# A change to a kernel

A Trainium2 kernel in raw Bass. Each change is traced through the code before it is run; then its result is given, and at the end why.

## The inputs

From the reference program:

~~~python
kernel_name = 'mk_gnn_resnorm_d4_gnn_r8_0f7d98'
~~~

The reference program's inputs, by name, type and shape:

~~~text
x: float32 [6250, 128]
src: int32 [100000]
dst: int32 [100000]
edge_type_8: int32 [100000]
edge_weight: float32 [100000]
node_type_8: int32 [6250]
L0_gnn_weights: float32 [4, 128, 128]
L1_gnn_w_comp_k: float32 [8, 4]
L1_gnn_w_basis_k: float32 [4, 16384]
L1_gnn_w_comp_q: float32 [8, 4]
L1_gnn_w_basis_q: float32 [4, 16384]
L1_gnn_w_comp_v: float32 [8, 4]
L1_gnn_w_basis_v: float32 [4, 16384]
L1_gnn_w_comp_a: float32 [8, 4]
L1_gnn_w_basis_a: float32 [4, 16384]
L1_gnn_relation_pri: float32 [8, 8]
L1_gnn_relation_att: float32 [8, 8, 16, 16]
L1_gnn_relation_msg: float32 [8, 8, 16, 16]
L1_gnn_loop_weight: float32 [128, 128]
L1_gnn_bias: float32 [128]
L2_gnn_W_l: float32 [128, 128]
L2_gnn_W_r: float32 [128, 128]
L2_gnn_att: float32 [4, 32]
L2_gnn_bias: float32 [128]
L3_gnn_Wq: float32 [128, 128]
L3_gnn_bq: float32 [128]
L3_gnn_Wk: float32 [128, 128]
L3_gnn_bk: float32 [128]
L3_gnn_Wv: float32 [128, 128]
L3_gnn_bv: float32 [128]
L3_gnn_Wo: float32 [128, 128]
L3_gnn_bo: float32 [128]
~~~

## The kernel

This version passes the check below. Parts that the changes do not touch are left out, as marked.

~~~python
from contextlib import ExitStack
import concourse.bass as bass
from concourse import mybir
ALU = mybir.AluOpType
ACT = mybir.ActivationFunctionType
AX = mybir.AxisListType
F32 = mybir.dt.float32
BF16 = mybir.dt.bfloat16
I32 = mybir.dt.int32
P = 128
N = 6250
E = 100000
D = 128
NBLK = -(-N // P)
NP = NBLK * P
# ... lines 16 to 18 left out
G = 4
SLOTS = 4
EC = -(-E // (P * G * SLOTS)) * G * SLOTS
PADS = EC * P - E
EMAIN = E // P
HIS = NBLK + 1
CH = -(-((E + NBLK * (P - 1)) // P + -(-PADS // P)) // (G * SLOTS)) * G * SLOTS
NSLOT = CH * P
LEAD = 1
GROUPS = CH // G
ROUNDS = GROUPS // SLOTS
# ... lines 30 to 40 left out
def free_semaphores(nc, k):
    nc.clear_and_free_semaphores(k.semaphores)
    nc.all_engine_barrier()
    k.semaphores = []
def tools(nc, k, ctx, phase):
    def sb(name, shape, dt=F32):
        return ctx.enter_context(nc.sbuf_tensor(f"{phase}_{name}", shape, dt))
    def ps(name, shape, dt=F32):
        return ctx.enter_context(nc.psum_tensor(f"{phase}_{name}", shape, dt))
    def sem(name):
        semaphore = nc.alloc_semaphore(f"{phase}_{name}")
        k.semaphores.append(semaphore)
        return semaphore
    return sb, ps, sem
def load_blocks(nc, engine, chunk, count):
    _, regs = nc.values_load_multi_w_load_instructions(
        chunk, engines=[engine], min_val=0, max_val=NBLK - 1,
        skip_runtime_bounds_check_because="the table is clamped to the last block")
    return regs
def mark(nc, onehots, count, number):
    chunks, width = onehots.shape[1], onehots.shape[2]
    return nc.vector.tensor_tensor(
        onehots, count[:, 0:width].rearrange("p (a j) -> p a j", a=1).to_broadcast([P, chunks, width]),
        number.rearrange("p (g a) -> p g a", a=1).to_broadcast([P, chunks, width]), ALU.is_equal)
def in_rounds(engine, count, body):
    body(0, True)
    with engine.Fori(1, count) as i:
        body(i, False)
def make_constants(nc, k):
    with ExitStack() as ctx:
        sb, ps, sem = tools(nc, k, ctx, "const")
        pool_step = sem("pool_step")
        made = sem("made")
        block = ctx.enter_context(nc.Block())
# ... lines 75 to 87 left out
        def _(dve):
            dve.wait_ge(made, 1)
            nc.vector.tensor_copy(k.identb[:], k.ident[:])
            nc.vector.tensor_copy(k.countb[:], k.count[:])
def load_edges(nc, k, key, fields, rec, keys, prepare):
    with ExitStack() as ctx:
        sb, ps, sem = tools(nc, k, ctx, prepare)
# ... lines 95 to 101 left out
        block = ctx.enter_context(nc.Block())
        @block.sync
        def _(sp):
            sp.wait_ge(padded, 1)
            for n, field in enumerate([key, *fields]):
                tile = raw[:, n, :] if field.dtype == I32 else raw[:, n, :].bitcast(F32)
                sp.dma_start(tile[:, 0:EMAIN],
                             field[0:EMAIN * P].rearrange("(p c) -> p c", p=P)).then_inc(loaded, 16)
                sp.dma_start(tile[0:rest, EMAIN:EMAIN + 1],
                             field[EMAIN * P:E].rearrange("(p c) -> p c", c=1)).then_inc(loaded, 16)
        @block.vector
        def _(dve):
            nc.vector.memset(raw[:, 1:, EMAIN:], 0)
            nc.vector.memset(raw[:, 0, EMAIN:], NP).then_inc(padded, 1)
            dve.wait_ge(loaded, 32 * (len(fields) + 1))
# ... lines 117 to 119 left out
            for n in range(len(fields) + 1, 4):
                nc.vector.memset(rec[:, :, n], 0.0)
            nc.vector.tensor_single_scalar(hi[:], raw[:, 0, :], 7, ALU.arith_shift_right).then_inc(step, 1)
            nc.vector.tensor_single_scalar(lo[:], raw[:, 0, :], P - 1, ALU.bitwise_and).then_inc(step, 1)
# ... lines 124 to 130 stand in the diff
        pad = sb("pad", [P, CH, 4])
        filled = sem("filled")
        stored = sem("stored")
        block = ctx.enter_context(nc.Block())
        @block.vector
        def _(dve):
            nc.vector.memset(pad[:, :, 0:1], -1.0)
            nc.vector.memset(pad[:, :, 1:4], 0.0).then_inc(filled, 1)
        @block.sync
        def _(sp):
            sp.wait_ge(filled, 1)
            for table in tables:
                sp.dma_start(table[LEAD:LEAD + NSLOT, :].rearrange("(p c) f -> p (c f)", p=P),
                             pad[:].rearrange("p c f -> p (c f)")).then_inc(stored, 16)
                sp.dma_start(table[0:LEAD, :], pad[0:1, 0, :]).then_inc(stored, 16)
            sp.wait_ge(stored, 32 * len(tables))
def histogram(nc, k, keys, counts, name):
    with ExitStack() as ctx:
        sb, ps, sem = tools(nc, k, ctx, name)
# ... lines 150 to 153 left out
        zero = sb("zero", [P, P], BF16)
        total = ps("total", [HIS, P])
        onehots = sem("onehots")
        summed = sem("summed")
        zeroed = sem("zeroed")
        block = ctx.enter_context(nc.Block())
# ... lines 160 to 184 left out
        sb, ps, sem = tools(nc, k, ctx, name)
# ... lines 186 to 188 left out
        chunks = sb("chunks", [HIS, 1])
# ... lines 190 to 203 left out
        block = ctx.enter_context(nc.Block())
        @block.gpsimd
        def _(pool):
            nc.gpsimd.iota(chunk_no[:], [[1, CH]], base=0, channel_multiplier=0,
                           allow_small_or_imprecise_dtypes=True).then_inc(numbered, 1)
# ... lines 209 to 249 left out
        sb, ps, sem = tools(nc, k, ctx, name)
# ... lines 251 to 257 left out
        earlier = sb("earlier", [P, 2, G])
# ... lines 259 to 264 left out
        taken = sem("taken")
# ... lines 266 to 268 left out
        rows = sem("rows")
# ... lines 270 to 277 left out
        block = ctx.enter_context(nc.Block())
# ... lines 279 to 374 left out
def read_order(nc, k, table, o, breaks, ints, floats, name):
    with ExitStack() as ctx:
        sb, ps, sem = tools(nc, k, ctx, name)
# ... lines 378 to 382 left out
        fields = [(0, o.place)] + ints + floats
# ... lines 384 to 390 left out
        block = ctx.enter_context(nc.Block())
# ... lines 392 to 394 left out
        def _(sp):
            sp.dma_start(lst[:], chunk_major(LEAD)).then_inc(loaded, 16)
            sp.dma_start(prev[:], chunk_major(LEAD - 1)).then_inc(loaded, 16)
            sp.wait_ge(flagged, 2)
            sp.dma_start(breaks[0:NSLOT].rearrange("(q p e) -> p q e", q=QT, e=P), breaks_sb[:]).then_inc(stored, 16)
            sp.dma_start(breaks[NSLOT:NSLOT + P].rearrange("(a b) -> a b", a=1), end[:]).then_inc(stored, 16)
            sp.wait_ge(stored, 32)
# ... lines 402 to 420 left out
        def _(dve):
# ... lines 422 to 427 left out
            nc.vector.tensor_scalar(breaks_sb[:], starts[:], -BIG, None, ALU.mult).then_inc(flagged, 2)
            for n, (f, out) in enumerate(fields + [(None, o.begins)]):
                dve.wait_ge(turned_ok, n + 1)
                src = turned[:, 4 * (n % 2):4 * (n % 2) + QT // 4, 0:4 * TQ]
                dst = out[:, 0:CH].rearrange("p (a c) -> p a c", a=QT // 4)
                if n == 0:
                    base = o.block_base[:].rearrange("p (a c) -> p a c", a=QT // 4)
                    nc.vector.tensor_tensor(dst, src, base, ALU.subtract).then_inc(done, 1)
                else:
                    nc.vector.tensor_copy(dst, src).then_inc(done, 1)
# ... lines 438 to 459 stand in the diff
            with act.Fori(0, ROUNDS) as i:
                for s in range(SLOTS):
                    act.wait_ge(summed, i * SLOTS + s + 1)
                    nc.scalar.copy(ring[:, s, :], o.other[:, bass.ds((i * SLOTS + s) * G, G)]).then_inc(listed, 1)
        @block.gpsimd
        def _(pool):
            with pool.Fori(0, ROUNDS) as i:
                for s in range(SLOTS):
                    pool.wait_ge(listed, i * SLOTS + s + 1)
                    pool.sem_inc(running, 1)
                    for g in range(G):
                        nc.gpsimd.indirect_dma_start(rows[:, s, g, :], None, table_in,
                                                     bass.IndirectOffsetOnAxis(ap=ring[:, s, g:g + 1], axis=0),
                                                     ).then_inc(got[s], 16)
# ... lines 474 to 479 stand in the diff
                    pe.wait_ge(got[s], i * 16 * G + 16 * G)
# ... lines 481 to 516 stand in the diff
    strips = P // heads
    width = CH // strips
    length = width * P
    with ExitStack() as ctx:
        sb, ps, sem = tools(nc, k, ctx, name)
# ... lines 522 to 545 left out
        block = ctx.enter_context(nc.Block())
        @block.sync
        def _(sp):
            for s in range(strips):
                sp.dma_start(brk[s * heads:(s + 1) * heads, :],
                             breaks[s * length:(s + 1) * length + 1].rearrange("(a l) -> a l", a=1)
                             .to_broadcast([heads, length + 1])).then_inc(loaded, 16)
# ... lines 553 to 649 left out
NBD = NBLK + NBLK % 2
NPD = NBD * P
def score_pass(nc, k, o, index, table, row, head, values_at, store, spread, scores, extra, name):
    heads = D // head
    with ExitStack() as ctx:
        sb, ps, sem = tools(nc, k, ctx, name)
        rows = sb("rows", [P, SLOTS, G, row])
        ring = sb("ring", [P, SLOTS, G], I32)
        onehot = sb("onehot", [P, SLOTS, G, P], BF16)
# ... lines 659 to 666 stand in the diff
        running = sem("running")
        hot_ok = sem("hot_ok")
        turned_ok = sem("turned_ok")
# ... lines 670 to 687 stand in the diff
                for s in range(SLOTS):
                    n = i * SLOTS + s
                    b = s % 2
                    act.wait_ge(turned_ok, n + 2)
# ... lines 692 to 701 stand in the diff
                for s in range(SLOTS):
                    if store is not None and not first:
# ... lines 704 to 712 left out
        def _(sp):
            if store is not None:
# ... lines 715 to 719 left out
                for s in range(SLOTS):
                    sp.wait_ge(kept[s], 16 * ROUNDS)
        @block.tensor
        def _(pe):
            pe.sem_inc(turned_ok, 1)
            pe.sem_inc(spread_ok, 2)
            with pe.Fori(0, ROUNDS) as i:
                for s in range(SLOTS):
                    n = i * SLOTS + s
                    b = s % 2
                    blocks = load_blocks(nc, pe.engine, o.block[:, bass.ds(n * G, G)], G)
                    pe.wait_ge(hot_ok, n + 1)
                    pe.wait_ge(copied, n + 1)
                    for g in range(G):
                        last = nc.tensor.transpose(turned[:, b, g, :], onehot[:, s, g, :], k.identb[:])
# ... lines 735 to 752 stand in the diff
            def hot(n, s):
                mark(nc, onehot[:, s, :, :], k.count, o.place[:, bass.ds(n * G, G)]).then_inc(hot_ok, 1)
# ... lines 755 to 760 left out
            with dve.Fori(0, ROUNDS) as i:
                for s in range(SLOTS):
                    n = i * SLOTS + s
                    b = s % 2
                    here = bass.ds(n * G, G)
                    dve.wait_ge(spread_ok, n + 3)
# ... lines 767 to 773 stand in the diff
                        nc.vector.tensor_reduce(scores[:, here, :],
                                                pair[:, b, :, :].rearrange("p g (h f) -> p g h f", h=heads),
# ... lines 776 to 783 stand in the diff
                        nc.vector.scalar_tensor_tensor(out=flat, in0=flat, scalar=0.2, in1=flat, op0=ALU.mult,
                                                       op1=ALU.max).then_inc(d, 1)
                        dve.wait_ge(d, n * steps + 2)
                        nc.vector.tensor_tensor(flat, flat, att[:], ALU.mult).then_inc(d, 1)
                        dve.wait_ge(d, n * steps + 3)
                        nc.vector.tensor_reduce(scores[:, here, :],
                                                pair[:, b, :, :].rearrange("p g (h f) -> p g h f", h=heads),
# ... lines 791 to 797 stand in the diff
        sb, ps, sem = tools(nc, k, ctx, name)
        raised = sem("raised")
        block = ctx.enter_context(nc.Block())
        @block.scalar
        def _(act):
            for t in tensors:
                nc.scalar.activation(t[:], t[:], ACT.Exp).then_inc(raised, 1)
        @block.vector
        def _(dve):
            if begins is not None:
                dve.wait_ge(raised, len(tensors))
                t = tensors[-1]
                nc.vector.tensor_tensor(t[:], t[:], begins[:, 0:CH].rearrange("p (c a) -> p c a", a=1)
                                        .to_broadcast([P, CH, t[:].shape[2]]), ALU.mult)
def sum_pass(nc, k, o, store, weights, extras, total, name):
    extra_w = sum(t[:].shape[2] for t in extras)
    width = extra_w + (D if store is not None else 0)
    with ExitStack() as ctx:
        sb, ps, sem = tools(nc, k, ctx, name)
# ... lines 817 to 823 stand in the diff
        taken = sem("taken")
        weighed = sem("weighed")
        summed = sem("summed")
        added = sem("added")
        block = ctx.enter_context(nc.Block())
        if store is not None:
            @block.sync
            def _(sp):
                with sp.Fori(0, ROUNDS) as i:
                    for s in range(SLOTS):
                        sp.wait_ge(weighed, i * SLOTS + s + 1)
                        sp.dma_start(values[:, s, :], store[bass.ds(i * SLOTS + s, 1), :, :]
                                     .rearrange("a p f -> p (a f)")).then_inc(loaded[s], 16)
# ... lines 837 to 848 left out
        if store is not None:
            @block.gpsimd
            def _(pool):
                heads = weights[:].shape[2]
                pool.sem_inc(weighed, SLOTS)
                with pool.Fori(0, ROUNDS) as i:
                    for s in range(SLOTS):
                        pool.wait_ge(taken, i * SLOTS + s + 1)
                        pool.wait_ge(loaded[s], i * 16 + 16)
                        nc.gpsimd.tensor_tensor(
# ... lines 859 to 861 left out
                            .to_broadcast([P, G, heads, D // heads]), ALU.mult).then_inc(weighed, 1)
        @block.tensor
        def _(pe):
            pe.sem_inc(summed, SLOTS)
            with pe.Fori(0, ROUNDS) as i:
                for s in range(SLOTS):
                    n = i * SLOTS + s
                    b = s % 2
                    pe.wait_ge(hot, n + 1)
                    pe.wait_ge(taken, n + 1)
                    if store is not None:
                        pe.wait_ge(weighed, n + 1 + SLOTS)
# ... lines 874 to 880 stand in the diff
            dve.sem_inc(added, 2 * G - 1)
            nc.vector.memset(odd[:], 0.0)
            nc.vector.memset(total[:], 0.0).then_inc(added, 1)
            def add(n, b):
                blocks = load_blocks(nc, dve.engine, o.block[:, bass.ds(n * G, G)], G)
                dve.wait_ge(summed, n + SLOTS + 1)
                for g in range(G):
                    dve.wait_ge(added, n * G + g + 2 * G - 1)
                    here = (total, odd)[g % 2][:, bass.ds(blocks[g], 1), :]
                    part = sums[:, b, g // 2:g // 2 + 1, (g % 2) * width:(g % 2 + 1) * width]
                    nc.vector.tensor_tensor(here, here, part, ALU.add).then_inc(added, 1)
            def a_round(i, first):
# ... lines 893 to 900 stand in the diff
            for n in (GROUPS - 2, GROUPS - 1):
# ... lines 902 to 907 stand in the diff
    with ExitStack() as ctx:
        sb, ps, sem = tools(nc, k, ctx, name)
        rows = sb("rows", [P, SLOTS, G, row])
        ring = sb("ring", [P, SLOTS, G], I32)
        onehot = sb("onehot", [P, 2, G, P], BF16)
        onehot_f = sb("onehot_f", [P, 2, G, P])
        onehot_t = sb("onehot_t", [P, 2, G, P], BF16)
        pair = sb("pair", [P, 2, G, D])
        score = sb("score", [P, 2, G, heads])
        weight = sb("weight", [P, 2, G, heads])
        terms = sb("terms", [P, 2, G, D])
        turned = ps("turned", [P, 2, 2 * G, P], BF16)
        own = ps("own", [P, 2, G, D])
        sums = ps("sums", [P, 2, G, D])
# ... lines 922 to 928 left out
        spread_ok = sem("spread_ok")
# ... lines 930 to 932 left out
        summed = sem("summed")
        added = sem("added")
        d = sem("d")
        block = ctx.enter_context(nc.Block())
# ... lines 937 to 1009 left out
            def add(n, b, blocks, g):
                dve.wait_ge(added, n * G + g + 2 * G)
                here = total[:, bass.ds(blocks[g], 1), :]
                nc.vector.tensor_tensor(here, here, sums[:, b, g:g + 1, :], ALU.add).then_inc(added, 1)
# ... lines 1014 to 1072 left out
    count = [0]
# ... lines 1074 to 1082 left out
        sb, ps, sem = tools(nc, k, ctx, name)
# ... lines 1084 to 1087 left out
        block = ctx.enter_context(nc.Block())
        @block.sync
        def _(sp):
            for n, (_, source) in enumerate(pairs):
                sp.dma_start(w[:, n, :], source).then_inc(loaded, 16)
        @block.tensor
        def _(pe):
            pe.wait_ge(loaded, 16 * len(pairs))
            for n in range(len(pairs)):
                last = nc.tensor.transpose(turned[:, n * D:(n + 1) * D], w[:, n, :], k.ident[:])
            last.then_inc(turned_ok, 1)
        @block.vector
        def _(dve):
            dve.wait_ge(turned_ok, 1)
            for n, (out, _) in enumerate(pairs):
                nc.vector.tensor_copy(out, turned[:, n * D:(n + 1) * D])
def load_all(nc, k, pairs, name):
    with ExitStack() as ctx:
        sb, ps, sem = tools(nc, k, ctx, name)
        loaded = sem("loaded")
        block = ctx.enter_context(nc.Block())
        @block.sync
        def _(sp):
            for out, source in pairs:
                sp.dma_start(out, source).then_inc(loaded, 16)
            sp.wait_ge(loaded, 16 * len(pairs))
# ... lines 1114 to 1116 left out
    width = source.shape[2]
    with ExitStack() as ctx:
        sb, ps, sem = tools(nc, k, ctx, name)
# ... lines 1120 to 1122 left out
        block = ctx.enter_context(nc.Block())
        @block.scalar
        def _(act):
            for part in range(2):
                for n, piece in enumerate(pieces):
                    if part > 0:
                        act.wait_ge(left, n + 1)
                    nc.scalar.copy(spread[:, piece, part, at:at + width], source[:, piece, :]).then_inc(rounded, 1)
# ... lines 1131 to 1142 left out
        sb, ps, sem = tools(nc, k, ctx, name)
# ... lines 1144 to 1150 left out
        summed = sem("summed")
# ... lines 1152 to 1155 left out
        block = ctx.enter_context(nc.Block())
        spread = lambda t, n: t[:, n * PIECE:(n + 1) * PIECE].rearrange("p (b a) -> p b a", a=1).to_broadcast([P, PIECE, D])
# ... lines 1158 to 1189 left out
            def _(sp):
                full = NBLK - 1
                sp.wait_ge(scaled, PIECES)
                sp.dma_start(out[0:full * P, :].rearrange("(b p) f -> p b f", p=P), x[:, 0:full, :]).then_inc(stored, 16)
                sp.dma_start(out[full * P:N, :], x[0:TAIL, full, :]).then_inc(stored, 16)
                sp.wait_ge(stored, 32)
def polynomial(nc, k, hops, weights, name):
    with ExitStack() as ctx:
        sb, ps, sem = tools(nc, k, ctx, name)
# ... lines 1199 to 1205 left out
        own = sem("own")
# ... lines 1207 to 1209 left out
        added = sem("added")
        block = ctx.enter_context(nc.Block())
# ... lines 1212 to 1278 left out
        sb, ps, sem = tools(nc, k, ctx, name)
# ... lines 1280 to 1283 left out
        part = sb("part", [P, 2, NBD, 4 * BASES])
# ... lines 1285 to 1288 left out
        block = ctx.enter_context(nc.Block())
# ... lines 1290 to 1316 left out
        sb, ps, sem = tools(nc, k, ctx, name)
        priority = sb("priority", [P, TYPES * HEADS1])
        cleared = sem("cleared")
        loaded = sem("loaded")
        block = ctx.enter_context(nc.Block())
# ... lines 1322 to 1331 left out
        def _(sp):
            sp.dma_start(priority[:], row_on_all(pri.rearrange("t h -> (t h)"))).then_inc(loaded, 16)
            sp.wait_ge(cleared, 1)
            for source, out in ((att, att_sb), (msg, msg_sb)):
                for h in range(HEADS1):
                    sp.dma_start(out[h * head:(h + 1) * head, :, h * head:(h + 1) * head],
                                 source[:, h, :, :].rearrange("t i j -> i t j")).then_inc(loaded, 16)
# ... lines 1339 to 1348 left out
        sb, ps, sem = tools(nc, k, ctx, name)
# ... lines 1350 to 1355 left out
        rows = sb("rows", [P, 2, TYPES, 2 * D])
# ... lines 1357 to 1360 left out
        own = sem("own")
# ... lines 1362 to 1372 left out
        block = ctx.enter_context(nc.Block())
# ... lines 1374 to 1485 left out
        sb, ps, sem = tools(nc, k, ctx, name)
# ... lines 1487 to 1499 left out
        own = sem("own")
# ... lines 1501 to 1506 left out
        block = ctx.enter_context(nc.Block())
        @block.sync
        def _(sp):
            sp.dma_start(w[:].rearrange("p (b o) -> p b o", b=BASES), base.rearrange("b (i o) -> i b o", o=D)).then_inc(loaded, 16)
            sp.dma_start(wl[:], loop_w).then_inc(loaded, 16)
            sp.dma_start(bias_row[:], row_on_all(bias)).then_inc(loaded, 16)
# ... lines 1513 to 1597 left out
    width = w.shape[1]
    with ExitStack() as ctx:
        sb, ps, sem = tools(nc, k, ctx, name)
# ... lines 1601 to 1605 left out
        own = sem("own")
# ... lines 1607 to 1612 left out
        block = ctx.enter_context(nc.Block())
# ... lines 1614 to 1692 left out
        sb, ps, sem = tools(nc, k, ctx, name)
        pair = sb("pair", [P, PIECE, D])
        step = sem("step")
        block = ctx.enter_context(nc.Block())
# ... lines 1697 to 1711 left out
        sb, ps, sem = tools(nc, k, ctx, name)
# ... lines 1713 to 1718 left out
        block = ctx.enter_context(nc.Block())
        head = D // HEADS2
        @block.sync
        def _(sp):
            sp.dma_start(left[:], left_table[0:NP, :].rearrange("(b p) f -> p b f", p=P)).then_inc(loaded, 16)
            sp.dma_start(bias_row[:], row_on_all(bias)).then_inc(loaded, 16)
# ... lines 1725 to 1747 left out
        sb, ps, sem = tools(nc, k, ctx, name)
        rows = sb("rows", [P, NBLK, D + HEADS3])
# ... lines 1750 to 1753 left out
        block = ctx.enter_context(nc.Block())
# ... lines 1755 to 1766 left out
        def _(sp):
            sp.wait_ge(made, HEADS3)
            sp.dma_start(table[0:NP, D:2 * D + HEADS3].rearrange("(b p) f -> p b f", p=P), rows[:]).then_inc(stored, 16)
            sp.wait_ge(stored, 16)
def load_nodes(nc, k, x, hops, name):
    with ExitStack() as ctx:
        sb, ps, sem = tools(nc, k, ctx, name)
        cleared = sem("cleared")
        loaded = sem("loaded")
        full = NBLK - 1
        block = ctx.enter_context(nc.Block())
        @block.vector
        def _(dve):
            nc.vector.memset(k.x[:], 0.0).then_inc(cleared, 1)
# ... lines 1781 to 1791 left out
        sb, ps, sem = tools(nc, k, ctx, name)
        block = ctx.enter_context(nc.Block())
        @block.vector
        def _(dve):
            nc.vector.scalar_tensor_tensor(out=o.typed[:], in0=o.typed[:], scalar=float(NPD), in1=o.other[:],
                                           op0=ALU.mult, op1=ALU.add)
def graph_network(nc, a, out):
    k = Shared()
    k.semaphores = []
    with ExitStack() as ctx:
        def sb(name, shape, dt=F32):
            return ctx.enter_context(nc.sbuf_tensor(f"k_{name}", shape, dt))
        def dram(name, shape, dt=F32):
# ... lines 1805 to 1807 left out
        k.before = sb("before", [P, P])
        k.count = sb("count", [P, P])
# ... lines 1810 to 1813 left out
        by_src, by_dst = Order(), Order()
# ... lines 1815 to 1821 left out
        by_src.weight = sb("src_weight", [P, CH + SPARE])
        by_dst.typed = sb("dst_typed", [P, CH + SPARE], I32)
        hops = [dram(f"hops{h}", [NPD, D]) for h in range(3)]
# ... lines 1825 to 1829 left out
        row_table = dram("row_table", [NPD, 2 * D + HEADS3])
        make_constants(nc, k)
# ... lines 1832 to 1862 stand in the diff
        with ExitStack() as layer:
            scores = layer.enter_context(nc.sbuf_tensor("l1_scores", [P, CH, HEADS1], F32))
            with ExitStack() as first:
                spread = first.enter_context(nc.sbuf_tensor("l1_spread", [P, NBD, 3, D], BF16))
                with ExitStack() as dense:
                    def tmp(name, shape, dt=F32):
                        return dense.enter_context(nc.sbuf_tensor(f"l1_{name}", shape, dt))
# ... lines 1870 to 1888 left out
        with ExitStack() as layer:
            scores = layer.enter_context(nc.sbuf_tensor("l2_scores", [P, CH, HEADS2], F32))
            loops = layer.enter_context(nc.sbuf_tensor("l2_loops", [P, CH, HEADS2], F32))
            with ExitStack() as first:
                def tmp(name, shape, dt=F32):
                    return first.enter_context(nc.sbuf_tensor(f"l2_{name}", shape, dt))
# ... lines 1895 to 1924 left out
        with ExitStack() as layer:
            with ExitStack() as softmax:
                scores = softmax.enter_context(nc.sbuf_tensor("l3_scores", [P, CH, HEADS3], F32))
                with ExitStack() as first:
                    spread = first.enter_context(nc.sbuf_tensor("l3_spread_q", [P, NBD, 3, D], BF16))
                    with ExitStack() as dense:
                        def tmp(name, shape, dt=F32):
                            return dense.enter_context(nc.sbuf_tensor(f"l3_{name}", shape, dt))
# ... lines 1933 to 1946 left out
                        split_parts(nc, k, one[:], spread, 0, "l3_split_q")
                    score_pass(nc, k, by_src, by_src.other, key_table, D, D // HEADS3, 0, None, spread, scores, None,
                               "l3_score")
                maxima = softmax.enter_context(nc.sbuf_tensor("l3_maxima", [P, CH, HEADS3], F32))
# ... lines 1951 to 1957 stand in the diff
                    value_rows(nc, k, total, values, row_table, "l3_rows")
            total = layer.enter_context(nc.sbuf_tensor("l3_total", [P, NBD, D], F32))
            with ExitStack() as second:
                spread = second.enter_context(nc.sbuf_tensor("l3_spread_k", [P, NBD, 3, D], BF16))
                with ExitStack() as dense:
                    keys = dense.enter_context(nc.sbuf_tensor("l3_keys", [P, NBD, D], F32))
# ... lines 1964 to 1988 left out
~~~

## The check

Each version is built for the chip and then run in the instruction-level simulator with its race detector on. The run must end, and the outputs must be finite and agree with the reference within bounds. A version can fail by a data race, a semaphore race, a deadlock, NaN or inf, wrong values, a read of memory that it has not written, or a refusal by the build. The simulator fills memory that was never written with NaN and refuses most reads of bytes that still belong to an earlier tile.

## Change 1, to the kernel above

~~~diff
--- before.py
+++ after.py
@@ -124,7 +124,7 @@
             dve.wait_ge(step, 2)
             nc.vector.tensor_copy(keys[:, 0, 0:EC], hi[:])
             nc.vector.tensor_copy(keys[:, 1, 0:EC], lo[:])
-            nc.vector.memset(keys[:, :, EC:], 0.0)
+            nc.vector.memset(keys[:, :, EC:], -1.0)
 def prefill(nc, k, tables, name):
     with ExitStack() as ctx:
         sb, ps, sem = tools(nc, k, ctx, name)
@@ -438,22 +438,31 @@
             nc.vector.memset(o.place[:, CH:], -1.0)
             for _, out in ints + floats:
                 nc.vector.memset(out[:, CH:], 0)
-def hop(nc, k, o, table_in, table_out, name):
+def hop(nc, k, o, table_in, table_out, name, tally=None):
     with ExitStack() as ctx:
         sb, ps, sem = tools(nc, k, ctx, name)
         total = sb("total", [P, NBLK, D])
+        odd = sb("odd", [P, NBLK, D])
         rows = sb("rows", [P, SLOTS, G, D])
         ring = sb("ring", [P, SLOTS, G], I32)
-        weighted = sb("weighted", [P, 2, G, P])
+        weighted = sb("weighted", [P, SLOTS, G, P])
         sums = ps("sums", [P, 2, G, D])
         listed = sem("listed")
         got = [sem(f"got{s}") for s in range(SLOTS)]
         hot = sem("hot")
         summed = sem("summed")
         added = sem("added")
-        cleared = sem("cleared")
+        joined = sem("joined")
         stored = sem("stored")
         running = sem("running")
+        if tally is not None:
+            tally_hi = sb("tally_hi", [P, 2, G, HIS], BF16)
+            tally_lo = sb("tally_lo", [P, 2, G, P], BF16)
+            zero = sb("zero", [P, P], BF16)
+            tallies = ps("tallies", [HIS, P])
+            zeroed = sem("zeroed")
+            marked = sem("marked")
+            tallied = sem("tallied")
         block = ctx.enter_context(nc.Block())
         @block.scalar
         def _(act):
@@ -474,6 +483,10 @@
         @block.tensor
         def _(pe):
             pe.sem_inc(summed, SLOTS)
+            if tally is not None:
+                pe.sem_inc(tallied, 2)
+                pe.wait_ge(zeroed, 1)
+                nc.tensor.matmul(tallies[:], zero[:, 0:HIS], zero[:], start=True, stop=False, skip_group_check=True)
             with pe.Fori(0, ROUNDS) as i:
                 for s in range(SLOTS):
                     b = s % 2
@@ -481,36 +494,59 @@
                     pe.wait_ge(hot, i * SLOTS + s + 1)
                     pe.wait_ge(added, (i * SLOTS + s + 1) * G)
                     for g in range(G):
-                        last = nc.tensor.matmul(sums[:, b, g, :], weighted[:, b, g, :], rows[:, s, g, :],
+                        last = nc.tensor.matmul(sums[:, b, g, :], weighted[:, s, g, :], rows[:, s, g, :],
                                                 start=True, stop=True)
                     last.then_inc(summed, 1)
-        @block.vector
-        def _(dve):
-            def weigh(c, b, g):
-                return nc.vector.tensor_scalar(weighted[:, b, g, :], k.count[:], o.place[:, bass.ds(c, 1)],
-                                               o.weight[:, bass.ds(c, 1)], ALU.is_equal, ALU.mult)
+                    if tally is not None:
+                        pe.wait_ge(marked, i * SLOTS + s + 1)
+                        for g in range(G):
+                            last = nc.tensor.matmul(tallies[:], tally_hi[:, b, g, :], tally_lo[:, b, g, :], start=False,
+                                                    stop=False, skip_group_check=True)
+                        last.then_inc(tallied, 1)
+        @block.vector
+        def _(dve):
+            def weigh(n, s):
+                for g in range(G):
+                    c = bass.ds(n * G + g, 1)
+                    last = nc.vector.tensor_scalar(weighted[:, s, g, :], k.count[:], o.place[:, c], o.weight[:, c],
+                                                   ALU.is_equal, ALU.mult)
+                last.then_inc(hot, 1)
+            def add(n, b):
+                blocks = load_blocks(nc, dve.engine, o.block[:, bass.ds(n * G, G)], G)
+                dve.wait_ge(summed, n + SLOTS + 1)
+                for g in range(G):
+                    dve.wait_ge(added, n * G + g + 2 * G - 1)
+                    here = (total, odd)[g % 2][:, bass.ds(blocks[g], 1), :]
+                    nc.vector.tensor_tensor(here, here, sums[:, b, g:g + 1, :], ALU.add).then_inc(added, 1)
             dve.sem_inc(added, 2 * G - 1)
+            nc.vector.memset(odd[:], 0.0)
             nc.vector.memset(total[:], 0.0).then_inc(added, 1)
-            for g in range(G):
-                last = weigh(g, 0, g)
-            last.then_inc(hot, 1)
-            with dve.Fori(0, ROUNDS) as i:
+            if tally is not None:
+                nc.vector.memset(zero[:], 0.0).then_inc(zeroed, 1)
+            def a_round(i, first):
                 for s in range(SLOTS):
                     b = s % 2
                     n = i * SLOTS + s
-                    blocks = load_blocks(nc, dve.engine, o.block[:, bass.ds(n * G, G)], G)
-                    dve.wait_ge(summed, n + SLOTS)
-                    for g in range(G):
-                        last = weigh(n * G + G + g, 1 - b, g)
-                    last.then_inc(hot, 1)
-                    dve.wait_ge(summed, n + 1 + SLOTS)
-                    for g in range(G):
-                        dve.wait_ge(added, n * G + g + 2 * G)
-                        here = total[:, bass.ds(blocks[g], 1), :]
-                        nc.vector.tensor_tensor(here, here, sums[:, b, g:g + 1, :], ALU.add).then_inc(added, 1)
+                    dve.wait_ge(summed, n + 1)
+                    weigh(n, s)
+                    if tally is not None:
+                        dve.wait_ge(tallied, n + 1)
+                        group = bass.ds(n * G, G)
+                        mark(nc, tally_hi[:, b, :, :], k.count, tally[0][:, 0, group])
+                        mark(nc, tally_lo[:, b, :, :], k.count, tally[0][:, 1, group]).then_inc(marked, 1)
+                    if not (first and s < 2):
+                        add(n - 2, b)
+            in_rounds(dve, ROUNDS, a_round)
+            for n in (GROUPS - 2, GROUPS - 1):
+                add(n, n % 2)
+            dve.wait_ge(added, GROUPS * G + 2 * G)
+            nc.vector.tensor_tensor(total[:], total[:], odd[:], ALU.add).then_inc(joined, 1)
+            if tally is not None:
+                dve.wait_ge(tallied, GROUPS + 2)
+                nc.vector.tensor_copy(tally[1][:], tallies[:])
         @block.sync
         def _(sp):
-            sp.wait_ge(added, GROUPS * G + 2 * G)
+            sp.wait_ge(joined, 1)
             sp.dma_start(table_out.rearrange("(b p) f -> p b f", p=P), total[:]).then_inc(stored, 16)
             sp.wait_ge(stored, 16)
 def segment_maximum(nc, k, o, breaks, heads, scores, minus, keep, name):
@@ -659,8 +695,10 @@
         onehot_t = sb("onehot_t", [P, 2, G, P], BF16)
         pair = sb("pair", [P, 2, G, D])
         turned = ps("turned", [P, 2, 2 * G, P], BF16)
-        own = ps("own", [P, 2, G, D])
-        own_self = ps("own_self", [P, 2, 512]) if extra else None
+        more = heads if extra else 0
+        own = ps("own", [P, 2, 2, 512] if extra else [P, 2, 1, 512])
+        chunks = own.shape[2]
+        row_of = [(g * chunks // G, (g % (G // chunks)) * (D + more)) for g in range(G)]
         listed = sem("listed")
         got = [sem(f"got{s}") for s in range(SLOTS)]
         kept = [sem(f"kept{s}") for s in range(SLOTS)]
@@ -670,18 +708,17 @@
         copied = sem("copied")
         spread_ok = sem("spread_ok")
         scored = sem("scored")
-        self_ok = sem("self_ok")
         d = sem("d")
         steps = 3 if extra else 1
         block = ctx.enter_context(nc.Block())
+        def rows_in(b):
+            return own[:, b, :, 0:(G // chunks) * (D + more)].rearrange("p a (g f) -> p a g f", f=D + more)
         @block.scalar
         def _(act):
             def list_rows(n, s):
                 act.wait_ge(scored, n + 1)
                 nc.scalar.copy(ring[:, s, :], index[:, bass.ds(n * G, G)]).then_inc(listed, 1)
             act.sem_inc(copied, 2)
-            if extra:
-                act.sem_inc(self_ok, 2)
             for n in range(SLOTS - 1):
                 list_rows(n, n)
             with act.Fori(0, ROUNDS) as i:
@@ -692,10 +729,6 @@
                     act.wait_ge(spread_ok, n + 1)
                     nc.scalar.copy(onehot_t[:, b, :, :], turned[:, b, 0:G, :]).then_inc(copied, 1)
                     list_rows(n + SLOTS - 1, (s + SLOTS - 1) % SLOTS)
-                    if extra:
-                        act.wait_ge(spread_ok, n + 3)
-                        nc.scalar.copy(extra[1][:, bass.ds(n * G, G), :],
-                                       own_self[:, b, 0:G * heads].rearrange("p (g h) -> p g h", h=heads)).then_inc(self_ok, 1)
         @block.gpsimd
         def _(pool):
             def a_round(i, first):
@@ -735,18 +768,12 @@
                     last.then_inc(turned_ok, 1)
                     pe.wait_ge(copied, n + 3)
                     pe.wait_ge(scored, n + SLOTS - 1)
-                    if extra:
-                        pe.wait_ge(self_ok, n + 1)
                     for g in range(G):
+                        bank, at = row_of[g]
                         for part in range(3):
-                            last = nc.tensor.matmul(own[:, b, g, :], onehot_t[:, b, g, :],
-                                                    spread[:, bass.ds(blocks[g], 1), part, 0:D],
+                            last = nc.tensor.matmul(own[:, b, bank, at:at + D + more], onehot_t[:, b, g, :],
+                                                    spread[:, bass.ds(blocks[g], 1), part, 0:D + more],
                                                     start=(part == 0), stop=(part == 2))
-                        if extra:
-                            for part in range(3):
-                                last = nc.tensor.matmul(own_self[:, b, g * heads:(g + 1) * heads], onehot_t[:, b, g, :],
-                                                        spread[:, bass.ds(blocks[g], 1), part, D:D + heads],
-                                                        start=(part == 0), stop=(part == 2))
                     last.then_inc(spread_ok, 1)
         @block.vector
         def _(dve):
@@ -767,7 +794,8 @@
                     dve.wait_ge(got[s], i * 16 * G + 16 * G)
                     dve.wait_ge(scored, n + SLOTS - 1)
                     if not extra:
-                        nc.vector.tensor_tensor(pair[:, b, :, :], own[:, b, :, :], rows[:, s, :, 0:D],
+                        nc.vector.tensor_tensor(pair[:, b, :, :].rearrange("p (a g) f -> p a g f", a=chunks),
+                                                rows_in(b)[:, :, :, 0:D], rows[:, s, :, 0:D].rearrange("p (a g) f -> p a g f", a=chunks),
                                                 ALU.mult).then_inc(d, 1)
                         ahead(n, s)
                         dve.wait_ge(d, n + 1)
@@ -776,8 +804,11 @@
                                                 AX.X, ALU.add).then_inc(scored, 1)
                     else:
                         att, self_score, top = extra
-                        nc.vector.tensor_tensor(pair[:, b, :, :], own[:, b, :, :], rows[:, s, :, 0:D],
+                        nc.vector.tensor_tensor(pair[:, b, :, :].rearrange("p (a g) f -> p a g f", a=chunks),
+                                                rows_in(b)[:, :, :, 0:D], rows[:, s, :, 0:D].rearrange("p (a g) f -> p a g f", a=chunks),
                                                 ALU.add).then_inc(d, 1)
+                        nc.vector.tensor_copy(self_score[:, here, :].rearrange("p (a g) h -> p a g h", a=chunks),
+                                              rows_in(b)[:, :, :, D:D + more])
                         ahead(n, s)
                         dve.wait_ge(d, n * steps + 1)
                         flat = pair[:, b, :, :].rearrange("p g f -> p (g f)")
@@ -791,7 +822,6 @@
                                                 AX.X, ALU.add).then_inc(scored, 1)
             if extra:
                 dve.wait_ge(scored, GROUPS + SLOTS)
-                dve.wait_ge(self_ok, GROUPS + 2)
                 nc.vector.tensor_tensor(top[:, 0:CH, :], scores[:, 0:CH, :], self_score[:, 0:CH, :], ALU.max)
 def exponentials(nc, k, tensors, begins, name):
     with ExitStack() as ctx:
@@ -817,7 +847,7 @@
         values = sb("values", [P, SLOTS, G * D]) if store is not None else None
         terms = sb("terms", [P, SLOTS, G, width])
         odd = sb("odd", [P, total.shape[1], width])
-        onehot = sb("onehot", [P, 2, G, P])
+        onehot = sb("onehot", [P, SLOTS, G, P])
         sums = ps("sums", [P, 2, 2, 512])
         loaded = [sem(f"loaded{s}") for s in range(SLOTS)]
         hot = sem("hot")
@@ -874,7 +904,7 @@
                     pe.wait_ge(added, (n + 1) * G)
                     for g in range(G):
                         last = nc.tensor.matmul(sums[:, b, g // 2, (g % 2) * width:(g % 2 + 1) * width],
-                                                onehot[:, b, g, :], terms[:, s, g, :], start=True, stop=True)
+                                                onehot[:, s, g, :], terms[:, s, g, :], start=True, stop=True)
                     last.then_inc(summed, 1)
         @block.vector
         def _(dve):
@@ -893,8 +923,8 @@
                 for s in range(SLOTS):
                     n = i * SLOTS + s
                     b = s % 2
-                    dve.wait_ge(summed, n + SLOTS - 1)
-                    mark(nc, onehot[:, b, :, :], k.count, o.place[:, bass.ds(n * G, G)]).then_inc(hot, 1)
+                    dve.wait_ge(summed, n + 1)
+                    mark(nc, onehot[:, s, :, :], k.count, o.place[:, bass.ds(n * G, G)]).then_inc(hot, 1)
                     if not (first and s < 2):
                         add(n - 2, b)
             in_rounds(dve, ROUNDS, a_round)
@@ -902,6 +932,61 @@
                 add(n, n % 2)
             dve.wait_ge(added, GROUPS * G + 2 * G)
             nc.vector.tensor_tensor(total[:], total[:], odd[:], ALU.add)
+def small_sum_pass(nc, k, o, parts, total, name):
+    width = total.shape[2]
+    per_bank = 512 // width
+    banks = -(-NBLK // per_bank)
+    assert per_bank * width == 512
+    with ExitStack() as ctx:
+        sb, ps, sem = tools(nc, k, ctx, name)
+        terms = sb("terms", [P, SLOTS, G, width])
+        onehot = sb("onehot", [P, SLOTS, G, P])
+        zero = sb("zero", [P, 512])
+        sums = ps("sums", [P, banks * per_bank, width])
+        zeroed = sem("zeroed")
+        hot = sem("hot")
+        taken = sem("taken")
+        summed = sem("summed")
+        block = ctx.enter_context(nc.Block())
+        @block.scalar
+        def _(act):
+            with act.Fori(0, ROUNDS) as i:
+                for s in range(SLOTS):
+                    n = i * SLOTS + s
+                    act.wait_ge(summed, n + 1)
+                    at = 0
+                    for t in parts:
+                        w = t[:].shape[2]
+                        last = nc.scalar.copy(terms[:, s, :, at:at + w], t[:, bass.ds(n * G, G), :])
+                        at += w
+                    last.then_inc(taken, 1)
+        @block.tensor
+        def _(pe):
+            pe.sem_inc(summed, SLOTS)
+            pe.wait_ge(zeroed, 1)
+            for bank in range(banks):
+                nc.tensor.matmul(sums[:, bank * per_bank:(bank + 1) * per_bank, :], zero[:, 0:P], zero[:],
+                                 start=True, stop=False, skip_group_check=True)
+            with pe.Fori(0, ROUNDS) as i:
+                for s in range(SLOTS):
+                    n = i * SLOTS + s
+                    blocks = load_blocks(nc, pe.engine, o.block[:, bass.ds(n * G, G)], G)
+                    pe.wait_ge(hot, n + 1)
+                    pe.wait_ge(taken, n + 1)
+                    for g in range(G):
+                        last = nc.tensor.matmul(sums[:, bass.ds(blocks[g], 1), :], onehot[:, s, g, :],
+                                                terms[:, s, g, :], start=False, stop=False, skip_group_check=True)
+                    last.then_inc(summed, 1)
+        @block.vector
+        def _(dve):
+            nc.vector.memset(zero[:], 0.0).then_inc(zeroed, 1)
+            with dve.Fori(0, ROUNDS) as i:
+                for s in range(SLOTS):
+                    n = i * SLOTS + s
+                    dve.wait_ge(summed, n + 1)
+                    mark(nc, onehot[:, s, :, :], k.count, o.place[:, bass.ds(n * G, G)]).then_inc(hot, 1)
+            dve.wait_ge(summed, GROUPS + SLOTS)
+            nc.vector.tensor_copy(total[:], sums[:, 0:NBLK, :])
 def weigh_and_sum(nc, k, o, index, table, spread, total, name):
     heads = 8
     row = 2 * D + heads
@@ -1832,31 +1917,27 @@
         load_nodes(nc, k, a["x"], hops, "nodes")
         type_weights(nc, k, a["node_type_8"], [a[f"L1_gnn_w_comp_{p}"] for p in "qkva"], mix, "types")
         prefill(nc, k, [by_src.sorted, by_dst.sorted], "prefill")
-        for o, n, key, fields in ((by_src, "src", a["src"], [a["dst"], a["edge_weight"]]),
-                                  (by_dst, "dst", a["dst"], [a["src"], a["edge_type_8"]])):
+        def sort_edges(o, n, rec, keys, counts, ints, floats):
             with ExitStack() as sort:
-                def tmp(name, shape, dt=F32):
-                    return sort.enter_context(nc.sbuf_tensor(f"{n}_sort_{name}", shape, dt))
-                o.block_base = tmp("block_base", [P, CH])
-                with ExitStack() as early:
-                    def tmp2(name, shape, dt=F32):
-                        return early.enter_context(nc.sbuf_tensor(f"{n}_sort_{name}", shape, dt))
-                    rec = tmp2("rec", [P, EC, 4])
-                    keys = tmp2("keys", [P, 2, EC + 2 * G])
-                    counts = tmp2("counts", [HIS, P])
-                    first_place = tmp2("first_place", [HIS, P])
-                    load_edges(nc, k, key, fields, rec, keys, f"{n}_load")
-                    histogram(nc, k, keys, counts, f"{n}_count")
-                    place_blocks(nc, k, counts, first_place, o, f"{n}_base")
-                    scatter_edges(nc, k, rec, keys, first_place, o.sorted, f"{n}_scatter")
-                if o is by_src:
-                    read_order(nc, k, o.sorted, o, o.breaks, [(1, o.other)], [(2, o.weight)], f"{n}_read")
-                else:
-                    read_order(nc, k, o.sorted, o, o.breaks, [(1, o.other), (2, o.typed)], [], f"{n}_read")
+                o.block_base = sort.enter_context(nc.sbuf_tensor(f"{n}_block_base", [P, CH], F32))
+                first_place = sort.enter_context(nc.sbuf_tensor(f"{n}_first_place", [HIS, P], F32))
+                place_blocks(nc, k, counts, first_place, o, f"{n}_base")
+                scatter_edges(nc, k, rec, keys, first_place, o.sorted, f"{n}_scatter")
+                read_order(nc, k, o.sorted, o, o.breaks, ints, floats, f"{n}_read")
+        with ExitStack() as unsorted:
+            rec = unsorted.enter_context(nc.sbuf_tensor("rec", [P, EC, 4], F32))
+            keys = unsorted.enter_context(nc.sbuf_tensor("keys", [P, 2, CH], F32))
+            counts = unsorted.enter_context(nc.sbuf_tensor("counts", [HIS, P], F32))
+            load_edges(nc, k, a["src"], [a["dst"], a["edge_weight"]], rec, keys, "src_load")
+            histogram(nc, k, keys, counts, "src_count")
+            sort_edges(by_src, "src", rec, keys, counts, [(1, by_src.other)], [(2, by_src.weight)])
+            load_edges(nc, k, a["dst"], [a["src"], a["edge_type_8"]], rec, keys, "dst_load")
+            hop(nc, k, by_src, a["x"], hops[0][0:NP, :], "hop0", (keys, counts))
+            free_semaphores(nc, k)
+            sort_edges(by_dst, "dst", rec, keys, counts, [(1, by_dst.other), (2, by_dst.typed)], [])
         typed_rows(nc, k, by_dst, "typed")
-        free_semaphores(nc, k)
-        for h in range(3):
-            hop(nc, k, by_src, a["x"] if h == 0 else hops[h - 1], hops[h][0:NP, :], f"hop{h}")
+        for h in range(1, 3):
+            hop(nc, k, by_src, hops[h - 1], hops[h][0:NP, :], f"hop{h}")
         polynomial(nc, k, hops, a["L0_gnn_weights"], "poly")
         layernorm(nc, k, k.x, None, "norm0")
         free_semaphores(nc, k)
@@ -1951,7 +2032,7 @@
                 segment_maximum(nc, k, by_src, by_src.breaks, HEADS3, scores, [scores], maxima, "l3_max")
                 exponentials(nc, k, [scores], None, "l3_exp")
                 total = softmax.enter_context(nc.sbuf_tensor("l3_softmax_sums", [P, NBLK, 2 * HEADS3], F32))
-                sum_pass(nc, k, by_src, None, None, [scores, maxima], total, "l3_sum")
+                small_sum_pass(nc, k, by_src, [scores, maxima], total, "l3_sum")
                 with ExitStack() as rows:
                     values = rows.enter_context(nc.sbuf_tensor("l3_values", [P, NBD, D], F32))
                     load_all(nc, k, [(values[:], value_table.rearrange("(b p) f -> p b f", p=P))], "l3_load_v")
~~~

### Trace

1. Hunks in order.
- `load_edges`: the `keys` tail fill goes from 0.0 to -1.0.
- `hop` buffers: `odd`, a 4-slot `weighted`, `joined` for `cleared`, tally tiles, PSUM `tallies`, semaphores `zeroed`, `marked`, `tallied`.
- `hop` PE: zero matmul, `weighted[:, s]`, tally matmuls.
- `hop` DVE: `weigh`, delayed `add`, marks, join; SP waits on `joined`.
- `score_pass`: `own_self` merged into `own`; `self_ok` removed; DVE copies `self_score`.
- `sum_pass`: 4-slot `onehot`, wait `summed >= n+1`.
- New `small_sum_pass`: `sums` accumulated at a register offset.
- `graph_network`: shared `rec`, `keys` [P,2,CH], `counts`; `hop0` tallies; a semaphore free moves.

2. Constants. NBLK=49, HIS=50, EC=ceil(100000/2048)*16=784, PADS=352, CH=ceil((829+3)/16)*16=832, GROUPS=208, ROUNDS=52.

3. `keys` tail. The tally reads columns 0..831. `load_edges` copies 0:784 and memsets 784:832 with -1. `k.count` is read as column numbers from 0, so -1 gives an all-zero one-hot. Padded edges have key NP=6272, hi=49, inside HIS, as in `histogram`. Every column read has a writer under the name `keys`. The old width was 792 and 832 covers it. The bodies of `histogram` and `scatter_edges` are left out.

4. `weighted` slots. Can `weigh(n)` overwrite a slot PE still reads? `summed` is 4 plus finished groups. `dve.wait_ge(summed, n + 1)` at n=4 needs 5, so group 0 is done, the last reader of slot 0. At n=207 it needs 208, group 203, slot 3. PE waits `hot >= n+1` before reading. Closed by those two waits.

5. `sums` banks in `hop`. Each b is 4*128 fp32, one bank. PE group n waits `added >= (n+1)*4`; `added` is 8 after the memset, plus one per add. n=0 needs 4 and n=1 needs 8, both met without adds. n=2 needs 12, the four adds of group 0, which read bank 0. `add(n)` waits `summed >= n+5`, group n done. In `a_round`, `add(n - 2, b)` has the parity of n-2. No bank is shared in time.

6. Adds on one engine. Add j=4n+g waits `added >= j+7`. For j=2 that is 9, add 0 complete, the previous writer of `total`; j=3 needs 10, add 1, the previous writer of `odd`. For j=0 the value 7 is met by the `sem_inc` alone, but `add(0)` first waits `summed >= 5`, which follows `hot` from `weigh(0)`, issued behind the memsets. For j=1 it needs 8, the `total` memset, issued after the `odd` memset; the Trainium skill ("PSUM — Partial Sum Buffer") calls the VectorE queue strict FIFO. The join waits 208*4+8=840, all adds. SP then waits `joined`.

7. Cycle check in `hop`. DVE trip n: weigh(n), marks(n), add(n-2). PE trip n needs `hot` n+1, adds of n-2, `marked` n+1; all are issued in DVE trip n. DVE trip n needs `summed` of n-4, `tallied >= n+1` (2 preset, so tally n-2 done, the last reader of slot b), and `summed` of n-2. All come from earlier PE trips. ACT and Pool waits are unchanged. The final wait `tallied >= 210` equals 2+208, which is reachable.

8. `tallies` accumulation. The zero matmul, after `zeroed`, writes [50,128] with start=True; operands are bf16, M=50, N=128. The Trainium skill ("PSUM — Partial Sum Buffer") states that a start matmul clears written-bits over its whole bank on the quadrants it writes. Do the start=True matmuls into `sums` hit the tally bank? `sums` is 4096 bytes, two whole banks, allocated first; `tallies` follows in a third. The counts survive. The copy to `counts` follows the 210 wait, and `counts` is next read in `dst_base`, a later block. One-hot 0/1 values are exact in bf16.

9. `score_pass`, not extra. chunks=1, more=0, `row_of` = (0,0),(0,128),(0,256),(0,384): the old layout, one bank per b. `rows_in(b)` is [P,1,4,128] and matches the rearranged `pair`.

10. `score_pass`, extra. chunks=2, `row_of` = (0,0),(0,D+h),(1,0),(1,D+h). Two rows fit 512 for h up to 128; HEADS2 is left out. Each three-part group ends before the next start in its bank, so only finished data loses its bits. PSUM is 2 banks of `turned` plus 4, as the old 2+2+2. `spread[..., 0:D+more]` joins two ranges that were both read before.

11. The moved `self_score` copy. It reads `own[b]` after `spread_ok >= n+3`. Can PE overwrite at n+2 too early? PE waits `scored >= n+2+3`, which with the preset of 4 (final wait GROUPS+SLOTS) is the reduce of group n. The copy has no increment, but the reduce is later on the same FIFO queue with three waits on `d` between them. The final max reads `self_score` after `scored >= 212`, behind the last copy in the same way. All four `self_ok` uses are removed together. ACT no longer reads that bank.

12. `sum_pass`. The wait n+1 against four slots is the count of step 4; slot s on both sides.

13. `small_sum_pass` shapes. If HEADS3=8 (`weigh_and_sum` sets heads=8 with row 2D+heads, the width of `row_table`), width=16, per_bank=32, banks=2, `sums` [P,64,16]. The zero matmuls write 512 fp32 columns per bank from fp32 operands, setting all bits; the output pattern is [32,16] contiguous and has as many elements as `zero[:]`. Later matmuls with start=False accumulate at block*16 columns; block 48 ends at column 784, inside 1024, never across a bank. ACT and DVE reuse slot s after `summed >= n+1`, group n-4. The copy out waits 212 = 4+208, a single PSUM input.

14. Legality of `sums[:, bass.ds(blocks[g], 1), :]` as matmul output. This is a register-held PSUM destination. The Trainium skill ("PSUM — Partial Sum Buffer") speaks of register-held PSUM output offsets reaching the chip for VectorE and ScalarE; for a matmul output the Trainium skill does not say. The offset is a multiple of 64 bytes, fp32, with registers loaded on `pe.engine` and bounded to 48. No printed line makes it illegal; it stays an open point.

15. Space and semaphores. `hop0` now coexists with `rec` 12544, `keys` 6656, `counts` 512 bytes. Its own tiles: 25088*2 + 8192*2 + 64 + 800 + 2048 + 256 = 69728. Together that is about 89 KiB; the persistent tiles are partly left out, so no total can be formed. `read_order` now also keeps 19.7 KB live. The first free now comes after one sort, a load and `hop0` (14 semaphores), fewer than two sorts. The second span holds one sort, two hops, `poly` and `norm0`; exact counts are left out.

16. Weighing. No race, cycle or unwritten read was found in the printed lines. The riskiest new access is the increment-free `self_score` copy, closed by `pe.wait_ge(scored, n + SLOTS - 1)` on the later reduce. The open build points are step 14 and the unformed space total. The version is expected to pass.

Verdict before the run: it passes the check (chance of passing: 66 in 100).

### Result

The version passed the check.

## Why change 1 passed

A near version failed with a data race:

~~~text
PsumBankConflict: PSUM bank conflict (core 0): DVE READ(l2_score_own) and the earlier Activation READ(l2_score_own) both use PSUM bank 2, partitions 0-31, and nothing orders them: the earlier instruction is Activation instruction #4138 and engine DVE is only synchronized with Activation instructions through #4136.
Prior Instruction I-8107 : ACT TensorCopy out=[dt.float32@l2_loops_set:R[Activation_tmp_8114][[3328, 128], [1, 16]]] in=[dt.float32@l2_score_own_set+128:[[2048, 128], [512, 2], [132, 2], [1, 4]]]  update:S[l2_score_self_ok]++1
[cut]
~~~

From that version to this one (the hunks that bear on the fault; 8 others are left out):

~~~diff
--- before.py
+++ after.py
@@ -701,5 +709,4 @@
         spread_ok = sem("spread_ok")
         scored = sem("scored")
-        self_ok = sem("self_ok")
         d = sem("d")
         steps = 3 if extra else 1
@@ -713,6 +720,4 @@
                 nc.scalar.copy(ring[:, s, :], index[:, bass.ds(n * G, G)]).then_inc(listed, 1)
             act.sem_inc(copied, 2)
-            if extra:
-                act.sem_inc(self_ok, 2)
             for n in range(SLOTS - 1):
                 list_rows(n, n)
@@ -725,8 +730,4 @@
                     nc.scalar.copy(onehot_t[:, b, :, :], turned[:, b, 0:G, :]).then_inc(copied, 1)
                     list_rows(n + SLOTS - 1, (s + SLOTS - 1) % SLOTS)
-                    if extra:
-                        act.wait_ge(spread_ok, n + 3)
-                        nc.scalar.copy(extra[1][:, bass.ds(n * G, G), :].rearrange("p (a g) h -> p a g h", a=chunks),
-                                       rows_in(b)[:, :, :, D:D + more]).then_inc(self_ok, 1)
         @block.gpsimd
         def _(pool):
@@ -768,6 +769,4 @@
                     pe.wait_ge(copied, n + 3)
                     pe.wait_ge(scored, n + SLOTS - 1)
-                    if extra:
-                        pe.wait_ge(self_ok, n + 1)
                     for g in range(G):
                         bank, at = row_of[g]
@@ -809,4 +808,6 @@
                                                 rows_in(b)[:, :, :, 0:D], rows[:, s, :, 0:D].rearrange("p (a g) f -> p a g f", a=chunks),
                                                 ALU.add).then_inc(d, 1)
+                        nc.vector.tensor_copy(self_score[:, here, :].rearrange("p (a g) h -> p a g h", a=chunks),
+                                              rows_in(b)[:, :, :, D:D + more])
                         ahead(n, s)
                         dve.wait_ge(d, n * steps + 1)
@@ -822,5 +823,4 @@
             if extra:
                 dve.wait_ge(scored, GROUPS + SLOTS)
-                dve.wait_ge(self_ok, GROUPS + 2)
                 nc.vector.tensor_tensor(top[:, 0:CH, :], scores[:, 0:CH, :], self_score[:, 0:CH, :], ALU.max)
 def exponentials(nc, k, tensors, begins, name):
~~~

The riskiest place is the merge of `own_self` into `own` in `score_pass`. The Trainium skill ("PSUM — Partial Sum Buffer") states the deciding rule: two engines on one bank and quadrant at once collide, even two readers of disjoint columns. The message agrees.

In the near version ScalarE copied `rows_in(b)[:, :, :, D:D + more]`. The message prints that operand: `l2_score_own` at offset 128, rows of 132, 4 columns. The VectorE reader is not named; it is likely the `ALU.add` on `rows_in(b)[:, :, :, 0:D]`. Both engines are released by `spread_ok >= n + 3`, and nothing orders them within a group: `pe.wait_ge(self_ok, n + 1)` covers only the copy of group n-2. In the original kernel ScalarE read `own_self`, a separate tensor, so its banks were not those of `own`.

This version moves the read to `nc.vector.tensor_copy(self_score[:, here, :]...)`, which leaves VectorE as the only reader of `own`. TensorE rewrites slot b for group n+2 after `pe.wait_ge(scored, n + SLOTS - 1)`, value n+5. With a preset of 4, implied by the final wait `GROUPS + SLOTS`, that is the reduce of group n, issued behind the copy and three waits on `d`. That reduce takes over the role of `self_ok`. A chip run: not run.

The trace in hindsight. Step 11 decided it, with the `scored` count n+5 and the clause "ACT no longer reads that bank", though it never stated the read-against-read collision rule. Step 15 has two slips that do not change the verdict: its 89440 bytes are about 87 KiB, not 89 KiB, and `read_order` now also keeps `first_place` (512 bytes), so 20.2 KB stay live, not 19.7 KB. The result settles, for this check only, the register-offset matmul output of step 14 and the space and semaphore totals of step 15. The message gives 4 heads and rows of 132, inside the bound of step 10. Resting on left-out lines or a guess: step 3 (contents of `k.count`), step 8 (bank of `tallies`), step 11 (preset of `scored`), step 13 (HEADS3=8), step 15 ("fewer than two sorts"). Steps 6 and 11 took FIFO queue order as completion order, which the simulator pass does not settle for the chip.

To carry over. When a change packs two matmul outputs into the same PSUM bank and quadrant, list every engine that reads or writes there and check that they are one engine or are ordered by a semaphore, even for disjoint columns. When the read moves to another engine and its semaphore is dropped, find the increment that now holds back the next matmul into the slot.
